# A change to a kernel

A Trainium2 kernel in raw Bass. Each change is traced through the code before it is run; then its result is given, and at the end why.

## The inputs

From the reference program:

~~~python
kernel_name = 'mk_xattn_seq_d1_seqx_r4_ef9d15'
~~~

The reference program's inputs, by name, type and shape:

~~~text
x: float32 [4, 512, 512]
ctx_2048: float32 [4, 64, 512]
L0_xattn_ln1_scale: float32 [512]
L0_xattn_ln1_offset: float32 [512]
L0_xattn_wq1: float32 [512, 2048]
L0_xattn_bq1: float32 [2048]
L0_xattn_wk1: float32 [512, 2048]
L0_xattn_bk1: float32 [2048]
L0_xattn_wv1: float32 [512, 2048]
L0_xattn_bv1: float32 [2048]
L0_xattn_wo1: float32 [2048, 512]
L0_xattn_bo1: float32 [512]
L0_xattn_bias_k1: float32 [1, 1, 16, 128]
L0_xattn_bias_v1: float32 [1, 1, 16, 128]
L0_xattn_ln2_scale: float32 [512]
L0_xattn_ln2_offset: float32 [512]
L0_xattn_wq2: float32 [512, 2048]
L0_xattn_bq2: float32 [2048]
L0_xattn_wk2: float32 [512, 2048]
L0_xattn_bk2: float32 [2048]
L0_xattn_wv2: float32 [512, 2048]
L0_xattn_bv2: float32 [2048]
L0_xattn_wo2: float32 [2048, 512]
L0_xattn_bo2: float32 [512]
L0_xattn_bias_k2: float32 [1, 1, 16, 128]
L0_xattn_bias_v2: float32 [1, 1, 16, 128]
L0_xattn_ln_mlp_scale: float32 [512]
L0_xattn_ln_mlp_offset: float32 [512]
L0_xattn_w_fc1: float32 [512, 2048]
L0_xattn_b_fc1: float32 [2048]
L0_xattn_w_fc2: float32 [2048, 512]
L0_xattn_b_fc2: float32 [512]
~~~

## The kernel

This version passes the check below. Parts that the changes do not touch are left out, as marked.

~~~python
import concourse.bass as bass
from concourse import mybir
from contextlib import ExitStack
F32 = mybir.dt.float32
F16 = mybir.dt.float16
U32 = mybir.dt.uint32
ALU = mybir.AluOpType
ACT = mybir.ActivationFunctionType
AX = mybir.AxisListType
RMAX = bass.bass_isa.ReduceOp.max
P = 128
B, Q, S, D, H, K, F = 4, 512, 64, 512, 16, 128, 2048
LAYERS = 2
C = D // P
TPB = Q // P
NT_ALL = B * TPB
HS = H * S
BS = B * S
J = HS // P
FC = F // P
BLK = 512
MB = B * C * HS // BLK
SPARE = 2
WPARTS = 4
WB = FC // WPARTS
W2_AT = MB + 6
EPS = 1e-5
QK_SCALE = float(K) ** -0.5
TOP = 2.0 ** 14
LN_MAX = 23.0
EXP_MASK = 0x7F800000
MLP_AHEAD = 3
V_BQ, V_BK, V_BV, V_BIASK, V_BIASV, V_LNS, V_LNO = 0, H, 2 * H, 3 * H, 4 * H, 5 * H, 5 * H + C
V_LAYER = 5 * H + 2 * C
V_MLP = LAYERS * V_LAYER
V_ALL = V_MLP + 2 * C + FC
def wait_past(eng, sem, count):
    if not isinstance(count, int) or count > 0:
        eng.wait_ge(sem, count)
def alone(eng, passed):
    eng.sem_inc(passed, 1)
def program(nc, x_d, ctx_d, w_d, vec_d, rows_d, w12_d, y_d):
    with ExitStack() as ctx:
        def sb(name, shape, dt=F32):
            return ctx.enter_context(nc.sbuf_tensor(name, shape, dt))
        def sem(name):
            return ctx.enter_context(nc.semaphore(name))
        store = sb("store", [P, (2 * MB + SPARE) * BLK])
# ... lines 49 to 53 left out
        hT = sb("hT", [P, 2, 2, C, P], F16)
        xh = sb("xh", [P, D])
        crow = sb("crow", [P, D])
# ... lines 57 to 59 left out
        vec = sb("vec", [P, V_ALL])
# ... lines 61 to 71 left out
        mx = sb("mx", [P, 2, H])
        mw = sb("mw", [P, 2 * WPARTS])
        lm = sb("lm", [P, 8])
        gm = sb("gm", [P, 8])
        up = sb("up", [P, 16])
        dn = sb("dn", [P, 16])
        UP_LN, UP_M, UP_VW, UP_W1, UP_W2, UP_G = 0, 3, 4, 5, 6, 7
        DN_L, DN_VW, DN_F1, DN_F2 = 8, 9, 10, 11
        bound = sb("bound", [P, 4])
        ring = [ring_or_ls[:, s] for s in range(2)]
        ls = [ring_or_ls[:, s] for s in range(2)]
        cT = ctx_or_pt[:].rearrange("p (c s) -> p c s", c=C)
        kv = kv_or_ph[:, 0:2 * BS].rearrange("p (s n) -> p s n", s=2)
# ... lines 85 to 88 left out
        m_cols = store[:, SPARE * BLK:(SPARE + MB) * BLK].rearrange("p (g n) -> p g n", g=B * C)
        vw_out = store[:, (SPARE + MB) * BLK:].rearrange("p (b j n) -> p b j n", b=B, j=J)
        g32 = qk_bias[:, 0:2 * Q].rearrange("p (s n) -> p s n", s=2)
        gh = qk_bias[:, 2 * Q:4 * Q].bitcast(F16).rearrange("p (s a n) -> p s a n", s=2, a=2)
        pairs = [ctx.enter_context(nc.psum_tensor(f"pair{s}", [P, 2 * BLK], F32)) for s in range(2)]
        singles = [ctx.enter_context(nc.psum_tensor(f"single{s}", [P, 2 * BLK], F32)) for s in range(1)]
        ptp = singles[0]
        ptp16 = ptp[:].bitcast(F16).rearrange("p (a n) -> p a n", a=2)
        acc = ctx.enter_context(nc.psum_tensor("acc", [P, BLK], F32))
        ntp = ctx.enter_context(nc.psum_tensor("ntp", [P, BLK], F32))
        s_vec = sem("s_vec")
        s_x = [sem(f"s_x{b}") for b in range(B)]
        s_ctx = sem("s_ctx")
        s_ring_a = [sem(f"s_ring_a{s}") for s in range(2)]
        s_ring_b = [sem(f"s_ring_b{s}") for s in range(2)]
# ... lines 104 to 114 left out
        s_lm = sem("s_lm")
# ... lines 116 to 118 left out
        s_kv = sem("s_kv")
        s_qkb_mm = sem("s_qkb_mm")
        s_qkb = sem("s_qkb")
        s_prep_mm = sem("s_prep_mm")
        s_prep = sem("s_prep")
        s_mag = sem("s_mag")
        s_crow = sem("s_crow")
        s_crow_mm = sem("s_crow_mm")
        s_crow_ok = sem("s_crow_ok")
        s_hi = sem("s_hi")
# ... lines 129 to 163 left out
        s_passed = [sem(f"s_passed{e}") for e in range(3)]
        block = ctx.enter_context(nc.Block())
        def prep_use(l, phase, h):
            return 2 * H * l + H * phase + h
        def split_base(l, what):
            return 2 * MB * l + MB * what
        LOOP_T0, LOOP_STEPS = 2, NT_ALL - 4
        def vw_blocks(t):
            return {2: (0, 1), 3: (2, 3), 4: (4, 5), 5: (6, 7)}.get(t, ())
        def mlp_rows_at(b, half):
            slot = MB if isinstance(b, int) and b == 0 else FC + C * b
            at = (2 * slot + C * half) * BLK
            return halves[:, bass.ds(at, C * Q)].rearrange("p (c t) -> p c t", c=C)
        def mlp_dst(b, half, q):
            return mlp_rows_at(b, half)[:, :, q * P:(q + 1) * P]
        def mlp_block(k):
            f = k // 2
            if k % 2 == 0:
                return s_w1[f // WB], f, UP_W1
            return s_w2[f // WB], W2_AT + f, UP_W2
        def late_blocks(f):
            return range(2 * (f + MLP_AHEAD), min(2 * (f + MLP_AHEAD + 1), 2 * FC))
        @block.sync
        def _(sp):
            sp.dma_start(vec[:], vec_d).then_inc(s_vec, 16)
            sp.dma_start(ctx_or_pt[:], ctx_d).then_inc(s_ctx, 16)
            x_v = x_d.rearrange("(i p) d -> p i d", p=P)
            y_v = y_d.rearrange("(i p) d -> p i d", p=P)
            def load_a(l, u, slot):
                wait_past(sp, s_kv_mm, 2 * H * l + u - 1)
                alone(sp, s_passed[2])
                sp.dma_start(ring[slot][:, 0:D], w_d[l, u][:, 0:D]).then_inc(s_ring_a[slot], 16)
            def load_b(l, u, slot, crow_too):
                if crow_too:
                    sp.wait_ge(s_crow, H * l + u - H - 1)
                    alone(sp, s_passed[2])
                wait_past(sp, s_prep_mm, 2 * H * l + u - 1)
                alone(sp, s_passed[2])
                sp.dma_start(ring[slot][:, D:2 * D], w_d[l, u][:, D:2 * D]).then_inc(s_ring_b[slot], 16)
            for l in range(LAYERS):
                if l:
# ... lines 205 to 213 left out
                load_b(l, 0, 0, False)
                load_a(l, 2, 0)
                load_b(l, 1, 1, False)
                if l == 0:
                    for b in range(B):
                        sp.dma_start(x[:, b * TPB:(b + 1) * TPB, :],
                                     x_v[:, b * TPB:(b + 1) * TPB, :]).then_inc(s_x[b], 16)
                sp.wait_ge(s_acc0, l + 1)
                sp.dma_start(crow[0:1, :], rows_d[l:l + 1, :]).then_inc(s_row, 16)
                load_a(l, 3, 1)
                with sp.Fori(1, H // 2) as r:
                    for j in range(2):
                        load_b(l, 2 * r + j, j, False)
                        load_a(l, 2 * r + j + 2, j)
                for u in (H, H + 1):
                    load_b(l, u, u % 2, False)
                    load_a(l, u + 2, u % 2)
                with sp.Fori(H // 2 + 1, H - 1) as r:
                    for j in range(2):
                        load_b(l, 2 * r + j, j, True)
                        load_a(l, 2 * r + j + 2, j)
                for u in (2 * H - 2, 2 * H - 1):
                    load_b(l, u, u % 2, True)
            sp.wait_ge(s_L, NT_ALL * LAYERS - TPB)
            for n in range(WPARTS):
                at = (SPARE + n * WB) * BLK
                sp.dma_start(store[:, at:at + WB * BLK], w12_d[:, n * WB * BLK:(n + 1) * WB * BLK]).then_inc(s_w1[n], 16)
            sp.wait_ge(s_pv, NT_ALL * LAYERS - TPB)
            for n in range(WPARTS):
                at = (W2_AT + SPARE + n * WB) * BLK
                sp.dma_start(store[:, at:at + WB * BLK], w12_d[:, (FC + n * WB) * BLK:(FC + (n + 1) * WB) * BLK]).then_inc(s_w2[n], 16)
            sp.wait_ge(s_xc, NT_ALL * LAYERS)
            sp.dma_start(crow[:], rows_d[LAYERS:LAYERS + 1, :].to_broadcast([P, D])).then_inc(s_row, 16)
            with sp.Fori(0, NT_ALL) as i:
                sp.wait_ge(s_y, i + 1)
                alone(sp, s_passed[2])
                sp.dma_start(y_v[:, bass.ds(i, 1), :].squeeze(1), x[:, bass.ds(i, 1), :].squeeze(1)).then_inc(s_out, 16)
            sp.wait_ge(s_out, 16 * NT_ALL)
        @block.gpsimd
        def _(pool):
# ... lines 254 to 256 left out
            g.memset(ident[:], 0.0).then_inc(s_ident0, 1)
            pool.wait_ge(s_ident0, 1)
            g.affine_select(out=ident[:], in_=ident[:], compare_op=ALU.not_equal, fill=1.0, base=0,
                            pattern=[[-1, P]], channel_multiplier=1).then_inc(s_ident0, 1)
            pool.wait_ge(s_ident0, 2)
            g.tensor_scalar(ident16[:], ident[:], 1.0, 1.0, ALU.mult, ALU.mult).then_inc(s_const, 1)
            def all_max(n, count, cols=1):
                pool.wait_ge(s_lm, count)
                g.partition_all_reduce(gm[:, 0:cols], lm[:, 0:cols], P, RMAX).then_inc(s_gm, 1)
            def split_hi(count, slot, col):
                wait_past(pool, s_lo, count - 1)
                hi, src = halves[:, bass.ds(slot * 2 * BLK, BLK)], store[:, bass.ds((slot + SPARE) * BLK, BLK)]
                if isinstance(slot, int):
                    g.tensor_scalar(hi, src, up[:, col:col + 1], 1.0, ALU.mult, ALU.mult).then_inc(s_hi, 1)
                else:
                    alone(pool, s_passed[0])
                    g.tensor_tensor(hi, src, up[:, col:col + 1].to_broadcast([P, BLK]), ALU.mult).then_inc(s_hi, 1)
            def rstd_of(n):
                pool.wait_ge(s_mv, n + 1)
                alone(pool, s_passed[0])
                g.tensor_scalar(ve[:], mv[:, 1:2], EPS, 1.0, ALU.add, ALU.mult).then_inc(s_ve, 1)
                pool.wait_ge(s_ve, n + 1)
                g.tensor_tensor(rstd[:], ve[:], neg_half[:], ALU.pow).then_inc(s_rstd, 1)
            def split_h(n, hi, lo, moves=False):
                pool.wait_ge(s_h32, n + 1)
                alone(pool, s_passed[0])
                src = xh[:].rearrange("p (c q) -> p c q", c=C)
                if moves:
                    g.tensor_tensor(hi, src, ones[:].unsqueeze(1).to_broadcast([P, C, P]), ALU.mult).then_inc(s_hhi, 1)
                else:
                    g.tensor_scalar(hi, src, 1.0, 1.0, ALU.mult, ALU.mult).then_inc(s_hhi, 1)
                pool.wait_ge(s_hhi, n + 1)
                alone(pool, s_passed[0])
                g.tensor_tensor(lo, src, hi, ALU.subtract).then_inc(s_h, 1)
            def add_crow(n, tile, ready):
                pool.wait_ge(s_xh, n + 1)
                if ready > LAYERS:
                    pool.wait_ge(s_row, 16 * ready)
                else:
                    pool.wait_ge(s_crow_ok, ready)
                alone(pool, s_passed[0])
                g.tensor_tensor(x[:, bass.ds(tile, 1), :].squeeze(1), x[:, bass.ds(tile, 1), :].squeeze(1), crow[:], ALU.add).then_inc(s_xc, 1)
            def mlp_rows(b, q, part=None):
                n = NT_ALL * LAYERS + TPB * b + q
                if part in (None, 0):
                    rstd_of(n)
                if part in (None, 2):
                    split_h(n, mlp_dst(b, 0, q), mlp_dst(b, 1, q), not isinstance(b, int))
                if part in (None, 3):
                    add_crow(n, TPB * b + q, LAYERS + 1)
            def mlp_split(k):
                landed, slot, col = mlp_block(k)
                pool.wait_ge(landed, 16)
                split_hi(split_base(LAYERS, 0) + k, slot, col)
            for l in range(LAYERS):
                base = NT_ALL * l
                wait_past(pool, s_xc, NT_ALL * l)
                g.memset(crow[:], 0.0).then_inc(s_acc0, 1)
                if l == 0:
                    all_max(6, 1, cols=6)
                all_max(1, 2 + 2 * l, cols=1 if l else 4)
                pool.wait_ge(s_up, 2 + 2 * l)
                for r in range(2):
                    if l == 0 or r:
                        rstd_of(base + r)
                    for k in range(4 * r, 4 * r + 4):
                        split_hi(split_base(l, 0) + k, k, UP_M)
                    split_h(base + r, hT[:, r, 0], hT[:, r, 1])
                with pool.Fori(2, H // 2) as r:
                    for k in range(4):
                        split_hi(split_base(l, 0) + 4 * r + k, 4 * r + k, UP_M)
                all_max(1, 3 + 2 * l)
                rstd_of(base + 2)
                pool.wait_ge(s_up, 3 + 2 * l)
                def vw_hi(first, last):
                    for k in range(first, last):
                        split_hi(split_base(l, 0) + MB + k, MB + k, UP_VW)
                def tile_rows(r, k):
                    n = base + 4 * r + k
                    wait_past(pool, s_L, n - 1)
                    split_h(n, hT[:, k % 2, 0], hT[:, k % 2, 1])
                def tile_crow(r, k):
                    add_crow(base + 4 * r + k, 4 * r + k, l + 1)
                def tile_probs(r, k):
                    pool.wait_ge(s_rc, base + 4 * r + k + 1)
                    v = ls[k % 2].rearrange("p (h s) -> p h s", h=H)
                    g.tensor_tensor(v, v, tot[:, k % 2, :].unsqueeze(2).to_broadcast([P, H, S]),
                                    ALU.mult).then_inc(s_prob, 1)
                def pool_step(r, t):
                    for k in vw_blocks(t):
                        split_hi(split_base(l, 1) + J * (r + 1) + k, MB + J * (r + 1) + k, UP_VW)
                    if t + 2 < NT_ALL:
                        tile_rows(r, t + 2)
                        tile_crow(r, t + 2)
                    if t + 1 < NT_ALL:
                        rstd_of(base + 4 * r + t + 3)
                        tile_probs(r, t + 1)
# ... lines 354 to 390 left out
            def pool_batch(b, more):
                for f in range(FC):
# ... lines 393 to 398 left out
                    g.tensor_scalar(gh[:, f % 2, 0], g32[:, f % 2], up[:, UP_G:UP_G + 1], 1.0,
                                    ALU.mult, ALU.mult).then_inc(s_ghi, 1)
                    if isinstance(b, int) and b == 0 and f + MLP_AHEAD < 2 * FC:
                        for k in late_blocks(f):
# ... lines 403 to 410 left out
        def _(act):
            a = nc.scalar
            act.wait_ge(s_vec, 16)
            act.wait_ge(s_up, 1)
            def head_kv(l, phase, h, slot):
                u = prep_use(l, phase, h)
                act.wait_ge(s_kv_mm, u + 1)
                wait_past(act, s_prep_mm, u - 1)
                if phase == 0:
                    o = l * V_LAYER + V_BQ
                    a.activation(bq_now[:, slot:slot + 1], col(vec[:, o:o + H], h), ACT.Copy)
                a.activation(kv[:, slot], ptp[:, slot * BLK:slot * BLK + BS], ACT.Identity,
                             bias=col(kvb[:, l, phase], h)).then_inc(s_kv, 1)
            def col(v, h):
                return v[:, bass.ds(h, 1)]
            def head_m(l, h, slot):
                n = H * l + h
                act.wait_ge(s_qkb_mm, n + 1)
                a.activation(qk_bias[:].rearrange("p (b n) -> p b n", b=B)[:, :, bass.ds(h * S, S)],
                             acc[:, 0:BS].rearrange("p (b s) -> p b s", b=B), ACT.Copy,
                             scale=QK_SCALE).then_inc(s_qkb, 1)
                act.wait_ge(s_prep_mm, prep_use(l, 0, h) + 1)
                a.activation(m_out[:, :, :, bass.ds(h * S, S)],
                             pairs[slot][:].rearrange("p (c b s) -> p c b s", c=C, b=B),
                             ACT.Copy).then_inc(s_prep, 1)
            def head_vw(l, h, hh, slot):
                act.wait_ge(s_prep_mm, prep_use(l, 1, h) + 1)
                for par in range(2):
                    src = pairs[slot][S * par:S * (par + 1), :].rearrange("p (g n) -> p g n", g=2)
                    last = a.activation(vw_out[S * slot:S * (slot + 1), par::2, hh, :], src, ACT.Copy)
                last.then_inc(s_prep, 1)
            def affine(n, vector):
                act.wait_ge(s_nt, n + 1)
                for c in range(C):
                    last = a.activation(xh[:, c * P:(c + 1) * P], ntp[:, c * P:(c + 1) * P], ACT.Identity,
                                        scale=lnv[:, vector, c:c + 1], bias=lnv[:, vector, C + c:C + c + 1])
                last.then_inc(s_h32, 1)
            def look_at(l, n):
                if l:
                    return
                wait_past(act, s_wm, 16 * n)
                at = (SPARE + MB) * BLK + n * (WB * BLK)
                src = w12_d[:, bass.ds(n * (WB * BLK), WB * BLK)]
                act.dma_start(store[:, bass.ds(at, WB * BLK)], src).then_inc(s_wm, 16)
            for l in range(LAYERS):
# ... lines 456 to 471 left out
                if l == 0:
                    act.wait_ge(s_wm_mag, 2 * WPARTS)
                def two_heads(r):
                    for j in range(2):
                        head_kv(l, 1, 2 * r + j + 1, (j + 1) % 2)
                        head_vw(l, 2 * r + j, r, j)
                for r in range(2):
                    two_heads(r)
                    affine(base + r, l)
                with act.Fori(2, H // 2 - 1) as r:
                    two_heads(r)
                head_kv(l, 1, H - 1, 1)
                head_vw(l, H - 2, H // 2 - 1, 0)
                head_vw(l, H - 1, H // 2 - 1, 1)
                act.wait_ge(s_crow_mm, l + 1)
                a.activation(crow[:], acc[:], ACT.Copy).then_inc(s_crow_ok, 1)
                def tile_exp(r, k):
                    n = base + 4 * r + k
                    act.wait_ge(s_top, n + 1)
                    a.activation(etop[:, k % 2], top[:, k % 2], ACT.Exp, scale=-1.0).then_inc(s_etop, 1)
                    act.wait_ge(s_sub, n + 1)
                    a.activation(ls[k % 2], ls[k % 2], ACT.Exp).then_inc(s_exp, 1)
                def probs_hi(r, k):
                    n = base + 4 * r + k
                    act.wait_ge(s_prob, n + 1)
                    wait_past(act, s_tp, 2 * n)
                    a.activation(ph[:, 0], ls[k % 2], ACT.Copy).then_inc(s_phi, 1)
                def probs_t(r, k):
                    n = base + 4 * r + k
                    wait_past(act, s_pv, n)
                    for half in range(2):
                        act.wait_ge(s_tp, 2 * n + half + 1)
                        a.activation(pt[:, half], ptp16[:, half, 0:HS], ACT.Copy).then_inc(s_pt, 1)
                def act_step(r, t):
                    if t < NT_ALL:
                        probs_hi(r, t)
                    probs_t(r, t - 1)
                    if t + 2 < NT_ALL:
                        affine(base + 4 * r + t + 2, l)
                    if t + 1 < NT_ALL:
                        tile_exp(r, t + 1)
# ... lines 513 to 523 left out
                def mlp_affine(q):
                    if l == LAYERS - 1:
                        affine(NT_ALL * LAYERS + q, LAYERS)
# ... lines 527 to 537 left out
            def act_batch(b, more):
                for f in range(FC):
                    n = FC * b + f
                    if more and f % 4 == 2:
                        affine(base + TPB * (b + 1) + f // 4, LAYERS)
                    act.wait_ge(s_fc1, n + 1)
                    wait_past(act, s_g, n - 1)
                    o = V_MLP + 2 * C + f
                    a.activation(g32[:, f % 2], ptp[:, (f % 2) * BLK:(f % 2 + 1) * BLK], ACT.Gelu,
                                 scale=dn[:, DN_F1:DN_F1 + 1], bias=vec[:, o:o + 1]).then_inc(s_gelu, 1)
# ... lines 548 to 552 left out
        def _(dve):
            v = nc.vector
            chained = [0]
            def link(instruction):
                chained[0] += 1
                instruction.then_inc(s_dve, 1)
                dve.wait_ge(s_dve, chained[0])
            def power(src, at, n=1):
                p_ap = dn[:, at:at + n]
                link(v.tensor_scalar(p_ap.bitcast(U32), src.bitcast(U32), EXP_MASK, None, ALU.bitwise_and))
                link(v.tensor_scalar(p_ap, p_ap, 2.0 ** -80, None, ALU.max))
                link(v.reciprocal(up[:, at:at + n], p_ap))
                link(v.tensor_scalar(up[:, at:at + n], up[:, at:at + n], TOP, None, ALU.mult))
                return v.tensor_scalar(p_ap, p_ap, 1.0 / TOP, None, ALU.mult)
# ... lines 567 to 586 left out
            def split_lo(count, slot, col):
                dve.wait_ge(s_hi, count + 1)
                v.scalar_tensor_tensor(halves[:, bass.ds(slot * 2 * BLK + BLK, BLK)],
                                       store[:, bass.ds((slot + SPARE) * BLK, BLK)], up[:, col:col + 1],
                                       halves[:, bass.ds(slot * 2 * BLK, BLK)],
                                       ALU.mult, ALU.subtract).then_inc(s_lo, 1)
            def mlp_split(k):
                landed, slot, col = mlp_block(k)
                dve.wait_ge(landed, 16)
                split_lo(split_base(LAYERS, 0) + k, slot, col)
            def row_stats(n, tile, loaded=None):
                if loaded is not None:
                    dve.wait_ge(loaded, 16)
                else:
                    dve.wait_ge(s_xr, n - NT_ALL + 1)
                v.bn_stats(stats[:], x[:, bass.ds(tile, 1), :].squeeze(1)).then_inc(s_bn, 1)
                dve.wait_ge(s_bn, n + 1)
                alone(dve, s_passed[1])
                v.bn_aggr(mv[:], stats[:]).then_inc(s_mv, 1)
            def norm_rows(n, tile):
                dve.wait_ge(s_rstd, n + 1)
                wait_past(dve, s_h, n)
                v.tensor_scalar(xh[:], x[:, bass.ds(tile, 1), :].squeeze(1), mv[:, 0:1], rstd[:, 0:1], ALU.subtract,
                                ALU.mult).then_inc(s_xh, 1)
            def look_at(n):
                dve.wait_ge(s_wm, 16 * (n + 1))
                v.tensor_reduce(mw[:, bass.ds(n, 1)], store[:, bass.ds((SPARE + MB) * BLK + n * (WB * BLK), WB * BLK)],
                                AX.X, ALU.max, apply_absolute_value=True).then_inc(s_wm_mag, 1)
            def head_mag(l, h):
                dve.wait_ge(s_prep, prep_use(l, 0, h) + 1)
                v.tensor_reduce(mx[:, 0, bass.ds(h, 1)], m_cols[:, :, bass.ds(h * S, S)], AX.XY, ALU.max,
                                apply_absolute_value=True).then_inc(s_mag, 1)
            for l in range(LAYERS):
                base = NT_ALL * l
                mags = (H + J) * l
                if l == 0:
                    for h in range(2):
                        head_mag(l, h)
                    with dve.Fori(1, H // 2) as r:
                        look_at(r - 1)
                        for j in range(2):
                            head_mag(l, 2 * r + j)
                    look_at(H // 2 - 1)
                    dve.wait_ge(s_wm_mag, 2 * WPARTS)
                    v.tensor_reduce(lm[:, 1:2], mw[:, 0:WPARTS], AX.X, ALU.max)
                    v.tensor_reduce(lm[:, 2:3], vec[:, V_MLP + 2 * C:V_ALL], AX.X, ALU.max, apply_absolute_value=True)
                    v.tensor_reduce(lm[:, 3:4], mw[:, WPARTS:2 * WPARTS], AX.X, ALU.max)
                else:
                    with dve.Fori(0, H) as h:
                        head_mag(l, h)
                dve.wait_ge(s_mag, mags + H)
                v.tensor_reduce(lm[:, 0:1], mx[:, 0, :], AX.X, ALU.max).then_inc(s_lm, 1)
                dve.wait_ge(s_gm, 2 + 2 * l)
                if l == 0:
                    link(power(gm[:, 1:2], UP_W1))
                    link(power(gm[:, 3:4], UP_W2))
                    link(v.tensor_scalar(bound[:, 3:4], gm[:, 1:2], bound[:, 2:3], float(D), ALU.mult, ALU.mult))
                    link(v.tensor_tensor(bound[:, 3:4], bound[:, 3:4], gm[:, 2:3], ALU.add))
                    link(power(bound[:, 3:4], UP_G))
                    link(v.tensor_tensor(dn[:, DN_F1:DN_F1 + 1], dn[:, UP_W1:UP_W1 + 1],
                                         dn[:, UP_LN + LAYERS:UP_LN + LAYERS + 1], ALU.mult))
                    link(v.tensor_tensor(dn[:, DN_F2:DN_F2 + 1], dn[:, UP_W2:UP_W2 + 1], dn[:, UP_G:UP_G + 1],
                                         ALU.mult))
                link(power(gm[:, 0:1], UP_M))
                link(v.tensor_scalar(dn[:, DN_L:DN_L + 1], dn[:, UP_M:UP_M + 1], dn[:, UP_LN + l:UP_LN + l + 1],
                                     QK_SCALE, ALU.mult, ALU.mult))
                v.tensor_scalar(dn[:, DN_L:DN_L + 1], dn[:, DN_L:DN_L + 1], 1.0, None,
                                ALU.mult).then_inc(s_up, 1)
                dve.wait_ge(s_row, 16 * (l + 1))
                def v_heads(r):
                    for j in range(2):
                        dve.wait_ge(s_ring_b[j], 16 * (H * l + H // 2 + r + 1))
                        wait_past(dve, s_crow, H * l + 2 * r + j)
                        o = l * V_LAYER + V_BIASV
                        v.scalar_tensor_tensor(crow[:], ring[j][:, D:2 * D], vec[:, bass.ds(2 * r + (o + j), 1)],
                                               crow[:], ALU.mult, ALU.add).then_inc(s_crow, 1)
                        for k in range(2):
                            split_lo(split_base(l, 0) + 4 * r + 2 * j + k, 4 * r + 2 * j + k, UP_M)
                    dve.wait_ge(s_prep, prep_use(l, 1, 2 * r + 1) + 1)
                    v.tensor_reduce(mx[:, 1, bass.ds(r, 1)], vw_out[:, :, r, :], AX.XY, ALU.max,
                                    apply_absolute_value=True).then_inc(s_mag, 1)
                for r in range(2):
                    if l == 0 or r:
                        row_stats(base + r, r, s_x[0] if l == 0 else None)
                    norm_rows(base + r, r)
                    v_heads(r)
                with dve.Fori(2, H // 2) as r:
                    v_heads(r)
                dve.wait_ge(s_mag, mags + H + J)
                v.tensor_reduce(lm[:, 0:1], mx[:, 1, 0:J], AX.X, ALU.max).then_inc(s_lm, 1)
                row_stats(base + 2, 2, s_x[0] if l == 0 else None)
                dve.wait_ge(s_gm, 3 + 2 * l)
                link(power(gm[:, 0:1], UP_VW))
                v.tensor_scalar(dn[:, DN_VW:DN_VW + 1], dn[:, UP_VW:UP_VW + 1], 1.0 / TOP, None,
                                ALU.mult).then_inc(s_up, 1)
                norm_rows(base + 2, 2)
                row_stats(base + 3, 3, s_x[0] if l == 0 else None)
                if l == 0:
                    for b in range(1, B):
                        dve.wait_ge(s_x[b], 16)
                def first_vw_lo(first, last):
                    for k in range(first, last):
                        split_lo(split_base(l, 0) + MB + k, MB + k, UP_VW)
                def tile_less_top(r, k):
                    n = base + 4 * r + k
                    slot = k % 2
                    heads = ls[slot].rearrange("p (h s) -> p h s", h=H)
                    tops = top[:, slot].unsqueeze(2).to_broadcast([P, H, S])
                    b = r + k // 4
                    dve.wait_ge(s_L, n + 1)
                    dve.wait_ge(s_qkb, H * (l + 1))
                    v.scalar_tensor_tensor(ls[slot], pairs[slot][:], dn[:, DN_L:DN_L + 1],
                                           qk_bias[:, bass.ds(b * HS, HS)], ALU.mult, ALU.add).then_inc(s_ls, 1)
                    dve.wait_ge(s_ls, n + 1)
                    v.tensor_reduce(top[:, slot], heads, AX.X, ALU.max).then_inc(s_top0, 1)
                    dve.wait_ge(s_top0, n + 1)
                    v.tensor_scalar(top[:, slot], top[:, slot], 0.0, None, ALU.max).then_inc(s_top, 1)
                    dve.wait_ge(s_top, n + 1)
                    v.tensor_tensor(heads, heads, tops, ALU.subtract).then_inc(s_sub, 1)
                def tile_sums(r, k):
                    n = base + 4 * r + k
                    slot = k % 2
                    dve.wait_ge(s_exp, n + 1)
                    v.tensor_reduce(tot[:, slot], ls[slot].rearrange("p (h s) -> p h s", h=H), AX.X,
                                    ALU.add).then_inc(s_sum, 1)
                    dve.wait_ge(s_sum, n + 1)
                    dve.wait_ge(s_etop, n + 1)
                    v.tensor_tensor(tot[:, slot], tot[:, slot], etop[:, slot], ALU.add).then_inc(s_tot, 1)
                    dve.wait_ge(s_tot, n + 1)
                    v.tensor_scalar(tot[:, slot], tot[:, slot], 1.0 / TOP, None, ALU.mult).then_inc(s_tot2, 1)
                    dve.wait_ge(s_tot2, n + 1)
                    v.reciprocal(tot[:, slot], tot[:, slot]).then_inc(s_rc, 1)
                def probs_lo(r, k):
                    n = base + 4 * r + k
                    dve.wait_ge(s_phi, n + 1)
                    v.tensor_tensor(ph[:, 1], ls[k % 2], ph[:, 0], ALU.subtract).then_inc(s_ph, 1)
                def tile_out(r, k):
                    m = base + 4 * r + k
                    x_tile = x[:, bass.ds(4 * r + k, 1), :].squeeze(1)
                    dve.wait_ge(s_pv, m + 1)
                    dve.wait_ge(s_xc, m + 1)
                    v.scalar_tensor_tensor(x_tile, acc[:], dn[:, DN_VW:DN_VW + 1], x_tile,
                                           ALU.mult, ALU.add).then_inc(s_xr, 1)
                def next_stats(r, k):
                    if k < NT_ALL:
                        row_stats(base + 4 * r + k, (4 * r + k) % NT_ALL, s_x[0] if l == 0 else None)
                def vw_lo(r, t):
                    for k in vw_blocks(t):
                        split_lo(split_base(l, 1) + J * (r + 1) + k, MB + J * (r + 1) + k, UP_VW)
# ... lines 736 to 746 left out
                    tile_out(r, t - 1)
                    if t != 5:
                        vw_lo(r, t)
                tile_less_top(0, 0)
                first_vw_lo(0, J // 2)
                tile_sums(0, 0)
                first_vw_lo(J // 2, J)
                norm_rows(base + 3, 3)
                tile_less_top(0, 1)
                probs_lo(0, 0)
                tile_sums(0, 1)
                probs_lo(0, 1)
                tile_less_top(0, 2)
# ... lines 760 to 774 left out
                    def mlp_stats(q):
                        row_stats(NT_ALL * LAYERS + q, q)
                    def mlp_norm(q):
                        norm_rows(NT_ALL * LAYERS + q, q)
# ... lines 779 to 822 left out
        def _(pe):
            t_ = nc.tensor
            def head_kv(l, phase, h, slot, slot_uses):
                u = prep_use(l, phase, h)
                pe.wait_ge(s_ring_a[slot], 16 * slot_uses)
                wait_past(pe, s_kv, u - 1)
                for c in range(C):
                    last = t_.matmul(ptp[:, slot * BLK:slot * BLK + BS], ring[slot][:, c * P:(c + 1) * P],
                                     cT[:, c, :], start=(c == 0), stop=(c == C - 1))
                last.then_inc(s_kv_mm, 1)
# ... lines 833 to 846 left out
            def head_vw(l, h, slot, slot_uses):
                u = prep_use(l, 1, h)
                pe.wait_ge(s_kv, u + 1)
                pe.wait_ge(s_prep, u - 1)
                pe.wait_ge(s_ring_b[slot], 16 * slot_uses)
                for g in range(2):
                    last = t_.matmul(pairs[slot][:, g * BLK:(g + 1) * BLK], kv[:, slot, g * P:(g + 1) * P],
                                     ring[slot][:, D:2 * D], start=True, stop=True)
                last.then_inc(s_prep_mm, 1)
            def transposes(n):
                pe.wait_ge(s_xh, n + 1)
                wait_past(pe, s_h32, n)
                for c in range(C):
                    last = t_.transpose(ntp[:, c * P:(c + 1) * P], xh[:, c * P:(c + 1) * P], ident[:])
                last.then_inc(s_nt, 1)
            pe.wait_ge(s_const, 1)
            for l in range(LAYERS):
# ... lines 864 to 878 left out
                def two_heads(r):
                    for j in range(2):
                        head_kv(l, 1, 2 * r + j + 1, (j + 1) % 2, uses + H // 2 + r + (j + 1) // 2 + 1)
                        head_vw(l, 2 * r + j, j, uses + H // 2 + r + 1)
                for r in range(2):
                    two_heads(r)
                    transposes(base + r)
                with pe.Fori(2, H // 2 - 1) as r:
                    two_heads(r)
                head_kv(l, 1, H - 1, 1, uses + H)
                head_vw(l, H - 2, 0, uses + H)
                head_vw(l, H - 1, 1, uses + H)
                pe.wait_ge(s_crow, H * (l + 1))
                pe.wait_ge(s_qkb, H * (l + 1))
                t_.matmul(acc[:], ones[:], crow[:], start=True, stop=True).then_inc(s_crow_mm, 1)
                pe.wait_ge(s_prep, prep_use(l + 1, 0, 0))
                def probs_transposes(r, k):
                    n = base + 4 * r + k
                    pe.wait_ge(s_ph, n + 1)
                    wait_past(pe, s_pt, 2 * n)
                    for half in range(2):
                        for j in range(J):
                            last = t_.transpose(ptp16[:, half, j * P:(j + 1) * P], ph[:, half, j * P:(j + 1) * P],
                                                ident16[:])
                        last.then_inc(s_tp, 1)
                def logits(r, k):
                    n = base + 4 * r + k
                    slot = k % 2
                    b = r + k // 4
                    pe.wait_ge(s_h, n + 1)
                    pe.wait_ge(s_lo, split_base(l, 0) + 2 * C * (b + 1))
                    wait_past(pe, s_ls, n - 1)
                    for c in range(C):
                        for half, mhalf in ((0, 0), (0, 1), (1, 0)):
                            for g in range(2):
                                at = (b * 2 * C + 2 * c + g) * 2 * BLK + mhalf * BLK
                                last = t_.matmul(pairs[slot][:, g * BLK:(g + 1) * BLK], hT[:, slot, half, c, :],
                                                 halves[:, bass.ds(at, BLK)], start=(c == 0 and half + mhalf == 0),
                                                 stop=(c == C - 1 and half == 1))
                    last.then_inc(s_L, 1)
                def attend(r, k):
                    n = base + 4 * r + k
                    b = r + k // 4
                    pe.wait_ge(s_pt, 2 * n + 2)
                    pe.wait_ge(s_lo, split_base(l, 1) + J * (b + 1))
                    pe.wait_ge(s_crow_ok, l + 1)
                    wait_past(pe, s_xr, n)
                    for j in range(J):
                        for half, vhalf in ((0, 0), (0, 1), (1, 0)):
                            at = (MB + b * J + j) * 2 * BLK + vhalf * BLK
                            last = t_.matmul(acc[:], pt[:, half, j * P:(j + 1) * P], halves[:, bass.ds(at, BLK)],
                                             start=(j == 0 and half + vhalf == 0), stop=(j == J - 1 and half == 1))
                    last.then_inc(s_pv, 1)
                def pe_step(r, t):
                    probs_transposes(r, t - 1)
                    if t + 1 < NT_ALL:
                        logits(r, t + 1)
                    if t + 2 < NT_ALL:
                        transposes(base + 4 * r + t + 2)
                    attend(r, t - 1)
                logits(0, 0)
                transposes(base + 2)
                logits(0, 1)
                logits(0, 2)
                transposes(base + 3)
                probs_transposes(0, 0)
                attend(0, 0)
                with pe.Fori(0, LOOP_STEPS // 4) as r:
                    for j in range(4):
                        pe_step(r, LOOP_T0 + j)
                def mlp_transposes(q):
                    if l == LAYERS - 1:
                        transposes(NT_ALL * LAYERS + q)
# ... lines 952 to 963 left out
            def fc1(b, f):
                n = FC * b + f
                wait_past(pe, s_gelu, n - 1)
                pe.wait_ge(s_lo, split_base(LAYERS, 0) + 2 * f + 1)
                pe.wait_ge(s_h, base + TPB * (b + 1))
                for c in range(C):
                    for whalf, half in ((0, 0), (0, 1), (1, 0)):
                        at = (f * 2 + whalf) * BLK + c * P
                        src = mlp_rows_at(b, half)[:, c, :]
                        last = t_.matmul(ptp[:, (f % 2) * BLK:(f % 2 + 1) * BLK], halves[:, at:at + P], src,
                                         start=(c == 0 and whalf + half == 0), stop=(c == C - 1 and whalf == 1))
                last.then_inc(s_fc1, 1)
# ... lines 976 to 988 left out
            def pe_batch(b, more):
                fc1(b, 0)
                for f in range(FC):
                    if f + 1 < FC:
                        fc1(b, f + 1)
                    if more and f % 4 == 1:
                        transposes(base + TPB * (b + 1) + f // 4)
                    fc2(b, f)
# ... lines 997 to 1000 left out
def kernel(**inputs):
# ... lines 1002 to 1005 left out
    def by_chunk(v):
        return v.reshape(-1, P).T
    def heads_in(m):
        return m.reshape(C, P, H, K).transpose(2, 1, 0, 3).reshape(H, P, C * K)
# ... lines 1010 to 1012 left out
    cols = []
# ... lines 1014 to 1029 left out
    args = [nc.dram_tensor(k + "_dram", v.shape, F32, kind="ExternalInput").ap() for k, v in arrays.items()]
    args.append(nc.dram_tensor("y_dram", (B * Q, D), F32, kind="ExternalOutput").ap())
# ... lines 1032 to 1035 left out
~~~

## The check

Each version is built for the chip and then run in the instruction-level simulator with its race detector on. The run must end, and the outputs must be finite and agree with the reference within bounds. A version can fail by a data race, a semaphore race, a deadlock, NaN or inf, wrong values, a read of memory that it has not written, or a refusal by the build. The simulator fills memory that was never written with NaN and refuses most reads of bytes that still belong to an earlier tile.

## Change 1, to the kernel above

~~~diff
--- before.py
+++ after.py
@@ -189,6 +189,8 @@
             sp.dma_start(ctx_or_pt[:], ctx_d).then_inc(s_ctx, 16)
             x_v = x_d.rearrange("(i p) d -> p i d", p=P)
             y_v = y_d.rearrange("(i p) d -> p i d", p=P)
+            def load_x(b):
+                sp.dma_start(x[:, b * TPB:(b + 1) * TPB, :], x_v[:, b * TPB:(b + 1) * TPB, :]).then_inc(s_x[b], 16)
             def load_a(l, u, slot):
                 wait_past(sp, s_kv_mm, 2 * H * l + u - 1)
                 alone(sp, s_passed[2])
@@ -196,6 +198,9 @@
             def load_b(l, u, slot, crow_too):
                 if crow_too:
                     sp.wait_ge(s_crow, H * l + u - H - 1)
+                    alone(sp, s_passed[2])
+                else:
+                    wait_past(sp, s_mag, 2 * H * l + u - 1)
                     alone(sp, s_passed[2])
                 wait_past(sp, s_prep_mm, 2 * H * l + u - 1)
                 alone(sp, s_passed[2])
@@ -214,10 +219,6 @@
                 load_b(l, 0, 0, False)
                 load_a(l, 2, 0)
                 load_b(l, 1, 1, False)
-                if l == 0:
-                    for b in range(B):
-                        sp.dma_start(x[:, b * TPB:(b + 1) * TPB, :],
-                                     x_v[:, b * TPB:(b + 1) * TPB, :]).then_inc(s_x[b], 16)
                 sp.wait_ge(s_acc0, l + 1)
                 sp.dma_start(crow[0:1, :], rows_d[l:l + 1, :]).then_inc(s_row, 16)
                 load_a(l, 3, 1)
@@ -225,6 +226,8 @@
                     for j in range(2):
                         load_b(l, 2 * r + j, j, False)
                         load_a(l, 2 * r + j + 2, j)
+                if l == 0:
+                    load_x(0)
                 for u in (H, H + 1):
                     load_b(l, u, u % 2, False)
                     load_a(l, u + 2, u % 2)
@@ -234,6 +237,9 @@
                         load_a(l, 2 * r + j + 2, j)
                 for u in (2 * H - 2, 2 * H - 1):
                     load_b(l, u, u % 2, True)
+                if l == 0:
+                    for b in range(1, B):
+                        load_x(b)
             sp.wait_ge(s_L, NT_ALL * LAYERS - TPB)
             for n in range(WPARTS):
                 at = (SPARE + n * WB) * BLK
@@ -260,7 +266,7 @@
                             pattern=[[-1, P]], channel_multiplier=1).then_inc(s_ident0, 1)
             pool.wait_ge(s_ident0, 2)
             g.tensor_scalar(ident16[:], ident[:], 1.0, 1.0, ALU.mult, ALU.mult).then_inc(s_const, 1)
-            def all_max(n, count, cols=1):
+            def all_max(count, cols):
                 pool.wait_ge(s_lm, count)
                 g.partition_all_reduce(gm[:, 0:cols], lm[:, 0:cols], P, RMAX).then_inc(s_gm, 1)
             def split_hi(count, slot, col):
@@ -313,21 +319,24 @@
                 wait_past(pool, s_xc, NT_ALL * l)
                 g.memset(crow[:], 0.0).then_inc(s_acc0, 1)
                 if l == 0:
-                    all_max(6, 1, cols=6)
-                all_max(1, 2 + 2 * l, cols=1 if l else 4)
+                    all_max(1, 6)
+                all_max(2 + 2 * l, 2 if l else 5)
                 pool.wait_ge(s_up, 2 + 2 * l)
-                for r in range(2):
-                    if l == 0 or r:
-                        rstd_of(base + r)
+                pool.wait_ge(s_prep, prep_use(l, 1, 0))
+                for r in range(3):
+                    if l == 0 and r == 0 or r == 2:
+                        rstd_of(base + r // 2)
                     for k in range(4 * r, 4 * r + 4):
                         split_hi(split_base(l, 0) + k, k, UP_M)
-                    split_h(base + r, hT[:, r, 0], hT[:, r, 1])
-                with pool.Fori(2, H // 2) as r:
+                    if r:
+                        split_h(base + r - 1, hT[:, r - 1, 0], hT[:, r - 1, 1])
+                with pool.Fori(3, H // 2) as r:
                     for k in range(4):
                         split_hi(split_base(l, 0) + 4 * r + k, 4 * r + k, UP_M)
-                all_max(1, 3 + 2 * l)
                 rstd_of(base + 2)
+                all_max(3 + 2 * l, 2)
                 pool.wait_ge(s_up, 3 + 2 * l)
+                pool.wait_ge(s_prep, prep_use(l + 1, 0, 0))
                 def vw_hi(first, last):
                     for k in range(first, last):
                         split_hi(split_base(l, 0) + MB + k, MB + k, UP_VW)
@@ -416,6 +425,7 @@
                 u = prep_use(l, phase, h)
                 act.wait_ge(s_kv_mm, u + 1)
                 wait_past(act, s_prep_mm, u - 1)
+                wait_past(act, s_mag, u - 1)
                 if phase == 0:
                     o = l * V_LAYER + V_BQ
                     a.activation(bq_now[:, slot:slot + 1], col(vec[:, o:o + H], h), ACT.Copy)
@@ -475,10 +485,11 @@
                     for j in range(2):
                         head_kv(l, 1, 2 * r + j + 1, (j + 1) % 2)
                         head_vw(l, 2 * r + j, r, j)
-                for r in range(2):
+                for r in range(3):
                     two_heads(r)
-                    affine(base + r, l)
-                with act.Fori(2, H // 2 - 1) as r:
+                    if r:
+                        affine(base + r - 1, l)
+                with act.Fori(3, H // 2 - 1) as r:
                     two_heads(r)
                 head_kv(l, 1, H - 1, 1)
                 head_vw(l, H - 2, H // 2 - 1, 0)
@@ -612,75 +623,87 @@
                 dve.wait_ge(s_wm, 16 * (n + 1))
                 v.tensor_reduce(mw[:, bass.ds(n, 1)], store[:, bass.ds((SPARE + MB) * BLK + n * (WB * BLK), WB * BLK)],
                                 AX.X, ALU.max, apply_absolute_value=True).then_inc(s_wm_mag, 1)
-            def head_mag(l, h):
-                dve.wait_ge(s_prep, prep_use(l, 0, h) + 1)
-                v.tensor_reduce(mx[:, 0, bass.ds(h, 1)], m_cols[:, :, bass.ds(h * S, S)], AX.XY, ALU.max,
+            def head_mag(l, phase, r, j):
+                dve.wait_ge(s_ring_b[j], 16 * (H * l + H // 2 * phase + r + 1))
+                v.tensor_reduce(mx[:, 0, bass.ds(2 * r + j, 1)], ring[j][:, D:2 * D], AX.X, ALU.max,
+                                apply_absolute_value=True)
+                dve.wait_ge(s_kv, prep_use(l, phase, 2 * r + j) + 1)
+                v.tensor_reduce(mx[:, 1, bass.ds(2 * r + j, 1)], kv[:, j], AX.X, ALU.max,
                                 apply_absolute_value=True).then_inc(s_mag, 1)
+            def all_heads_mag(l, phase):
+                dve.wait_ge(s_mag, prep_use(l, phase + 1, 0))
+                v.tensor_reduce(lm[:, 0:2], mx[:], AX.X, ALU.max).then_inc(s_lm, 1)
+            def product_scale(at):
+                link(v.tensor_scalar(bound[:, 3:4], gm[:, 0:1], gm[:, 1:2], float(K), ALU.mult, ALU.mult))
+                link(power(bound[:, 3:4], at))
             for l in range(LAYERS):
                 base = NT_ALL * l
-                mags = (H + J) * l
                 if l == 0:
-                    for h in range(2):
-                        head_mag(l, h)
+                    head_mag(l, 0, 0, 0)
+                    head_mag(l, 0, 0, 1)
                     with dve.Fori(1, H // 2) as r:
+                        for j in range(2):
+                            head_mag(l, 0, r, j)
                         look_at(r - 1)
-                        for j in range(2):
-                            head_mag(l, 2 * r + j)
                     look_at(H // 2 - 1)
                     dve.wait_ge(s_wm_mag, 2 * WPARTS)
-                    v.tensor_reduce(lm[:, 1:2], mw[:, 0:WPARTS], AX.X, ALU.max)
-                    v.tensor_reduce(lm[:, 2:3], vec[:, V_MLP + 2 * C:V_ALL], AX.X, ALU.max, apply_absolute_value=True)
-                    v.tensor_reduce(lm[:, 3:4], mw[:, WPARTS:2 * WPARTS], AX.X, ALU.max)
+                    v.tensor_reduce(lm[:, 2:3], mw[:, 0:WPARTS], AX.X, ALU.max)
+                    v.tensor_reduce(lm[:, 3:4], vec[:, V_MLP + 2 * C:V_ALL], AX.X, ALU.max, apply_absolute_value=True)
+                    v.tensor_reduce(lm[:, 4:5], mw[:, WPARTS:2 * WPARTS], AX.X, ALU.max)
                 else:
-                    with dve.Fori(0, H) as h:
-                        head_mag(l, h)
-                dve.wait_ge(s_mag, mags + H)
-                v.tensor_reduce(lm[:, 0:1], mx[:, 0, :], AX.X, ALU.max).then_inc(s_lm, 1)
+                    with dve.Fori(0, H // 2) as r:
+                        for j in range(2):
+                            head_mag(l, 0, r, j)
+                all_heads_mag(l, 0)
                 dve.wait_ge(s_gm, 2 + 2 * l)
                 if l == 0:
-                    link(power(gm[:, 1:2], UP_W1))
-                    link(power(gm[:, 3:4], UP_W2))
-                    link(v.tensor_scalar(bound[:, 3:4], gm[:, 1:2], bound[:, 2:3], float(D), ALU.mult, ALU.mult))
-                    link(v.tensor_tensor(bound[:, 3:4], bound[:, 3:4], gm[:, 2:3], ALU.add))
+                    link(power(gm[:, 2:3], UP_W1))
+                    link(power(gm[:, 4:5], UP_W2))
+                    link(v.tensor_scalar(bound[:, 3:4], gm[:, 2:3], bound[:, 2:3], float(D), ALU.mult, ALU.mult))
+                    link(v.tensor_tensor(bound[:, 3:4], bound[:, 3:4], gm[:, 3:4], ALU.add))
                     link(power(bound[:, 3:4], UP_G))
                     link(v.tensor_tensor(dn[:, DN_F1:DN_F1 + 1], dn[:, UP_W1:UP_W1 + 1],
                                          dn[:, UP_LN + LAYERS:UP_LN + LAYERS + 1], ALU.mult))
                     link(v.tensor_tensor(dn[:, DN_F2:DN_F2 + 1], dn[:, UP_W2:UP_W2 + 1], dn[:, UP_G:UP_G + 1],
                                          ALU.mult))
-                link(power(gm[:, 0:1], UP_M))
+                product_scale(UP_M)
                 link(v.tensor_scalar(dn[:, DN_L:DN_L + 1], dn[:, UP_M:UP_M + 1], dn[:, UP_LN + l:UP_LN + l + 1],
                                      QK_SCALE, ALU.mult, ALU.mult))
                 v.tensor_scalar(dn[:, DN_L:DN_L + 1], dn[:, DN_L:DN_L + 1], 1.0, None,
                                 ALU.mult).then_inc(s_up, 1)
                 dve.wait_ge(s_row, 16 * (l + 1))
+                def add_bias_v(r, j):
+                    wait_past(dve, s_crow, H * l + 2 * r + j)
+                    o = l * V_LAYER + V_BIASV
+                    v.scalar_tensor_tensor(crow[:], ring[j][:, D:2 * D], vec[:, bass.ds(2 * r + (o + j), 1)],
+                                           crow[:], ALU.mult, ALU.add).then_inc(s_crow, 1)
+                def m_lo(first, count):
+                    for k in range(count):
+                        split_lo(split_base(l, 0) + first + k, first + k, UP_M)
                 def v_heads(r):
                     for j in range(2):
-                        dve.wait_ge(s_ring_b[j], 16 * (H * l + H // 2 + r + 1))
-                        wait_past(dve, s_crow, H * l + 2 * r + j)
-                        o = l * V_LAYER + V_BIASV
-                        v.scalar_tensor_tensor(crow[:], ring[j][:, D:2 * D], vec[:, bass.ds(2 * r + (o + j), 1)],
-                                               crow[:], ALU.mult, ALU.add).then_inc(s_crow, 1)
-                        for k in range(2):
-                            split_lo(split_base(l, 0) + 4 * r + 2 * j + k, 4 * r + 2 * j + k, UP_M)
-                    dve.wait_ge(s_prep, prep_use(l, 1, 2 * r + 1) + 1)
-                    v.tensor_reduce(mx[:, 1, bass.ds(r, 1)], vw_out[:, :, r, :], AX.XY, ALU.max,
-                                    apply_absolute_value=True).then_inc(s_mag, 1)
-                for r in range(2):
-                    if l == 0 or r:
-                        row_stats(base + r, r, s_x[0] if l == 0 else None)
-                    norm_rows(base + r, r)
+                        head_mag(l, 1, r, j)
+                        add_bias_v(r, j)
+                        m_lo(4 * r + 2 * j, 2)
+                for r in range(3):
+                    if l == 0 and r == 0 or r == 2:
+                        row_stats(base + r // 2, r // 2, s_x[0] if l == 0 else None)
+                    if r != 1:
+                        norm_rows(base + r // 2, r // 2)
                     v_heads(r)
-                with dve.Fori(2, H // 2) as r:
+                with dve.Fori(3, H // 2 - 1) as r:
                     v_heads(r)
-                dve.wait_ge(s_mag, mags + H + J)
-                v.tensor_reduce(lm[:, 0:1], mx[:, 1, 0:J], AX.X, ALU.max).then_inc(s_lm, 1)
+                for j in range(2):
+                    head_mag(l, 1, H // 2 - 1, j)
+                    add_bias_v(H // 2 - 1, j)
+                all_heads_mag(l, 1)
+                m_lo(MB - 4, 4)
                 row_stats(base + 2, 2, s_x[0] if l == 0 else None)
+                norm_rows(base + 2, 2)
                 dve.wait_ge(s_gm, 3 + 2 * l)
-                link(power(gm[:, 0:1], UP_VW))
+                product_scale(UP_VW)
                 v.tensor_scalar(dn[:, DN_VW:DN_VW + 1], dn[:, UP_VW:UP_VW + 1], 1.0 / TOP, None,
                                 ALU.mult).then_inc(s_up, 1)
-                norm_rows(base + 2, 2)
-                row_stats(base + 3, 3, s_x[0] if l == 0 else None)
                 if l == 0:
                     for b in range(1, B):
                         dve.wait_ge(s_x[b], 16)
@@ -747,13 +770,14 @@
                     tile_out(r, t - 1)
                     if t != 5:
                         vw_lo(r, t)
+                first_vw_lo(0, J // 2)
                 tile_less_top(0, 0)
-                first_vw_lo(0, J // 2)
+                row_stats(base + 3, 3, s_x[0] if l == 0 else None)
+                norm_rows(base + 3, 3)
                 tile_sums(0, 0)
                 first_vw_lo(J // 2, J)
-                norm_rows(base + 3, 3)
+                probs_lo(0, 0)
                 tile_less_top(0, 1)
-                probs_lo(0, 0)
                 tile_sums(0, 1)
                 probs_lo(0, 1)
                 tile_less_top(0, 2)
@@ -880,10 +904,11 @@
                     for j in range(2):
                         head_kv(l, 1, 2 * r + j + 1, (j + 1) % 2, uses + H // 2 + r + (j + 1) // 2 + 1)
                         head_vw(l, 2 * r + j, j, uses + H // 2 + r + 1)
-                for r in range(2):
+                for r in range(3):
                     two_heads(r)
-                    transposes(base + r)
-                with pe.Fori(2, H // 2 - 1) as r:
+                    if r:
+                        transposes(base + r - 1)
+                with pe.Fori(3, H // 2 - 1) as r:
                     two_heads(r)
                 head_kv(l, 1, H - 1, 1, uses + H)
                 head_vw(l, H - 2, 0, uses + H)
@@ -936,11 +961,11 @@
                     if t + 2 < NT_ALL:
                         transposes(base + 4 * r + t + 2)
                     attend(r, t - 1)
+                transposes(base + 2)
                 logits(0, 0)
-                transposes(base + 2)
                 logits(0, 1)
+                transposes(base + 3)
                 logits(0, 2)
-                transposes(base + 3)
                 probs_transposes(0, 0)
                 attend(0, 0)
                 with pe.Fori(0, LOOP_STEPS // 4) as r:
~~~

### Trace

1. The diff in order.
 - SP: `load_x` is factored out. x[0] loads after the first `Fori`, x[1..3] after the last `load_b`. `load_b` in its False form gains a wait on `s_mag`.
 - Pool: `all_max(count, cols)` with cols 6, then 5 or 2, then 2. New waits on `s_prep`. Row work is spread over r=0..2, and `rstd_of(base + 2)` now precedes the last `all_max`.
 - ACT: `head_kv` gains an `s_mag` wait; `affine` moves one trip later.
 - DVE: magnitudes come from `ring` and `kv` instead of `m_cols` and `vw_out`. `lm`/`gm` columns shift by one, `product_scale` is added, and `m_lo`, `row_stats` and `norm_rows` move.
 - DVE prologue and PE `transposes`/`logits` are reordered.

2. `s_mag` count. `head_mag` increments once per head and phase, 2H = 32 per layer. `all_heads_mag(l, 0)` waits for 32l+16 and `all_heads_mag(l, 1)` for 32l+32. The old `mags` count (H+J per layer) has no printed user left. All increments come from DVE's single queue in order, so each threshold has one meaning.

3. Can `load_b` overwrite ring bytes before the new reduce reads them? Use u replaces use u-2, whose `head_mag` brings the count to 32l+u-1, the awaited value. u=2 waits for 1, u=15 for 14, u=16 for 15. In the `crow_too` form, u=18 waits `s_crow` ≥ 1; `add_bias_v` follows `head_mag` on DVE, which the Trainium skill's PSUM page calls a strict FIFO, so both reads are covered. For l=1, u=0 the `s_mag` value 31 does not cover layer 0's last crow read; that guard would lie under `if l:`, left out, and the hazard itself is not introduced here.

4. Can ACT overwrite `kv[:, slot]` under the reduce? Use u waits `s_mag` ≥ u-1, the `head_mag` of u-2. Head h uses slot h%2 and `head_mag` reads slot j for head 2r+j, so they match. `ph` may share `kv_or_ph`, yet its first write follows `s_prob`, hence DVE's `tile_sums`, hence all kv reduces. The ring wait, 16*(16l+8*phase+r+1), matches 16 loads per slot per layer: phase 1, r=0 expects 144, the ninth load. Both checks close.

5. Columns and operands. `mx[:]` is [128,2,16], so reducing X gives [128,2], matching `lm[:, 0:2]`; all 32 columns are written first. Layer 0 fills lm columns 2, 3, 4 and reduces 5; layer 1 reduces 2. DVE uses gm 2 and 4 for W1 and W2, 3 for the bias. `lm` is not rewritten before a `s_gm` wait, and `gm` not before `s_lm`. The first reduce in `head_mag` has no increment; the next DVE instruction carries it, so the awaited completion stands after it in the FIFO. `product_scale` passes through `link`, so `bound[:, 3:4]` is waited on before `power` reads it, and UP_G's use is finished by then.

6. Does the new scale stay right? M and VW contract K = 128 partitions of `kv` (bias included) with `ring`, so K·max|ring|·max|kv| is an upper bound. `power` rounds it down to a power of two, so scaled values stay below 2^15, inside fp16. A loose bound by perhaps 2^5 or 2^6 leaves the hi part in the hundreds, with the residual far above fp16's smallest step. `DN_L` and `DN_VW` derive from the same power, so scaling cancels.

7. Removed reads. The old `head_mag` also ordered M's producer before the splits. Now Pool waits `s_prep` ≥ 32l+16 before any M split and ≥ 32(l+1) before VW. `split_lo` waits `s_hi`, which follows Pool's wait. Layer 1's overwriting of `halves` still follows `s_up`, after DVE's layer 0 `tile_out`s.

8. Do the moved rows deadlock? DVE r=0: stats and norm of row 0, heads 0 and 1, lo 0..3. r=1: heads 2 and 3, lo 4..7. At r=2, `norm_rows(base+1)` needs `split_h(base)`, which needs `affine(base)` after ACT's `two_heads(1)`. The furthest kv there is head 4, waiting `s_mag` ≥ 32l+19, heads 0..2 of phase 1, already passed. Pool's `rstd_of(base+1)` precedes splits 8..11, so DVE is released. A middle trip, r=4, has splits 16..19 on both sides. At the end DVE leaves lo 28..31 until after `s_lm`; Pool issues hi 28..31, then `rstd_of(base+2)`, then `all_max`, while DVE does stats, norm, then waits `s_gm`. The order agrees.

9. Moved x loads. `load_x(0)` follows `load_a(17)`, needing `s_kv_mm` ≥ 16: phase 0 only, and phase 0 needs no x. The other loads follow `load_b(31)` with `s_crow` ≥ 14, whereas DVE waits for them after all crow adds. No cycle arises; readers of later tiles follow that wait.

10. ACT and `look_at`. `head_kv` now depends on DVE, which in turn waits `s_wm` in `look_at(r-1)`. Head u needs `head_mag(u-2)`, preceded on DVE by look number (u-2)//2-2. ACT's phase 0 loop is left out, so the position of its DMA is not printed; the dependency reaches about two trips back, a lag that interleaved issue would meet.

11. The prologue. DVE now runs VW lo 0..3, `tile_less_top(0,0)`, stats and norm of row 3, then `tile_sums(0,0)`. Norm 3 needs `rstd_of(base+3)` and `split_h(base+2)`; the latter needs transposes of row 2, which PE now issues before `logits(0,0)`, and `s_L` from `logits(0,0)`. PE's `transposes(base+3)` precedes `logits(0,2)` and needs only norm 3 and affine 2. Could Pool wait on `s_rc` in `tile_probs(0,0)` before those? Likewise, could ACT place `tile_exp(0,1)` before `probs_hi(0,0)`, since `probs_lo(0,0)` now precedes `tile_less_top(0,1)`? Pool's and ACT's prologues are left out. `act_step` puts `probs_hi(t)` ahead of `tile_exp(t+1)`, which suits the new order. The Pool order is undecided by printed lines.

12. Weighing. No printed line gives a race, bad operand or wrong scale. The riskiest new access is DVE's read of `kv[:, j]`, closed by `wait_past(act, s_mag, u - 1)`; the ring read is closed by `wait_past(sp, s_mag, 2 * H * l + u - 1)` in the False form of `load_b` and by the `s_crow` wait in the `crow_too` form. The remaining risk is a deadlock in the unprinted prologues. The forecast is a pass.

Verdict before the run: it passes the check (chance of passing: 71 in 100).

### Result

The version passed the check.

## Why change 1 passed

A near version failed with a data race:

~~~text
RaceCondition: Single-core race (core 0)
READ(store) without proper synchronization with prior op WRITE(store) which is Activation instruction #69, but this READ is only synchronized with Activation instructions through #67.
Prior Instruction I-2165 : ACT Activation wait:S[s_prep_mm]>=15 out=[dt.float32@store_set+1920:[[33792, 128], [1024, 4], [4096, 4], [1, 64]]] in=[dt.float32@pair0_set:[[1024, 128], [1, 1024]], 0, 1, 0] func=ActivationFunctionType.Copy  update:S[s_prep]++1
[cut]
~~~

From that version to this one:

~~~diff
--- before.py
+++ after.py
@@ -323,4 +323,5 @@
                 all_max(2 + 2 * l, 2 if l else 5)
                 pool.wait_ge(s_up, 2 + 2 * l)
+                pool.wait_ge(s_prep, prep_use(l, 1, 0))
                 for r in range(3):
                     if l == 0 and r == 0 or r == 2:
~~~

The easiest break lies in Pool's hi splits of M. `split_hi` reads `store`, where ACT writes M in `head_m`. The old `head_mag` waited on `s_prep` for every head, so `s_lm`, `s_gm` and `s_up` carried ACT's M writes on to Pool. The new `head_mag` reads `ring` and `kv` and waits only on `s_ring_b` and `s_kv`, so `s_up` no longer says that M is complete. Yet each 512-column block spans eight heads' 64-column slices. `pool.wait_ge(s_prep, prep_use(l, 1, 0))`, which is 32l+16, restores the order for all sixteen heads.

The near version lacks only that line. Its message names the ACT write that waits for `s_prep_mm` ≥ 15, which is head 14 of layer 0. Offset 1920 is 1024 spare columns plus 14·64, the M write of `head_m`. The read was ordered only through ACT #67, while this write is #69. The reading instruction is cut; likely it is one of Pool's M splits, as the added line stands just before them. The rule, from the message and the code: `s_kv` for a head does not cover ACT's later M writes. For VW, `pool.wait_ge(s_prep, prep_use(l + 1, 0, 0))` plays the same part; its removal was not run.

The trace in hindsight. The forecast was right. Step 7 decided it: it saw that the old `head_mag` ordered M's producer, and that the two new `s_prep` waits on Pool replace it. Step 12 ranked the `kv` read as riskiest; the near run shows that M's ordering hung on one line. Steps 10 and 11 rested on left-out lines (ACT's phase 0 loop, the Pool and ACT prologues), step 3 on the lines under `if l:`, and step 5 partly on the first `s_gm` wait, which is not printed. Step 6's bound of "2^5 or 2^6" was a guess. The pass settles the deadlock doubts of 10 and 11 and the precision doubt of 6 for the simulator run; it settles nothing about the chip.

To carry over. When a reduction is moved to other operands, list every later reader that relied on its old wait, and check that each is still ordered after the producer, by its own wait or through another engine's, here Pool's splits by the wait on `s_prep` for all sixteen heads and DVE's `split_lo` through `s_hi`.
